# A change to a kernel

A Trainium2 kernel in raw Bass. Each change is traced through the code before it is run; then its result is given, and at the end why.

## The inputs

From the reference program:

~~~python
kernel_name = 'mk_perceiver_d2_seqx_r4_2c201e'
~~~

The reference program's inputs, by name, type and shape:

~~~text
x: float32 [1, 128, 256]
ctx_768: float32 [1, 12544, 192]
L0_xattn_Wq: float32 [256, 512]
L0_xattn_Wk: float32 [192, 512]
L0_xattn_Wv: float32 [192, 512]
L0_xattn_Wo: float32 [512, 256]
L0_xattn_bo: float32 [256]
L0_attn_Wq: float32 [256, 256]
L0_attn_Wk: float32 [256, 256]
L0_attn_Wv: float32 [256, 256]
L0_attn_Wo: float32 [256, 256]
L0_ffn_router_w: float32 [256, 16]
L0_ffn_router_b: float32 [16]
L0_ffn_w_gate: float32 [16, 256, 352]
L0_ffn_w_up: float32 [16, 256, 352]
L0_ffn_w_down: float32 [16, 352, 256]
L0_ffn_sw_gate: float32 [256, 352]
L0_ffn_sw_up: float32 [256, 352]
L0_ffn_sw_down: float32 [352, 256]
L1_xattn_Wq: float32 [256, 256]
L1_xattn_bq: float32 [256]
L1_xattn_Wk: float32 [192, 256]
L1_xattn_bk: float32 [256]
L1_xattn_Wv: float32 [192, 256]
L1_xattn_bv: float32 [256]
L1_xattn_Wo: float32 [256, 256]
L1_xattn_bo: float32 [256]
L1_attn_Wq: float32 [256, 256]
L1_attn_bq: float32 [256]
L1_attn_Wk: float32 [256, 256]
L1_attn_bk: float32 [256]
L1_attn_Wv: float32 [256, 256]
L1_attn_bv: float32 [256]
L1_attn_Wo: float32 [256, 256]
L1_attn_bo: float32 [256]
L1_attn_g1: float32 [256]
L1_attn_be1: float32 [256]
L1_attn_W1: float32 [256, 1024]
L1_attn_b1: float32 [1024]
L1_attn_W2: float32 [1024, 256]
L1_attn_b2: float32 [256]
L1_attn_g2: float32 [256]
L1_attn_be2: float32 [256]
L1_ffn_Wr: float32 [256, 8]
L1_ffn_W1: float32 [8, 256, 1024]
L1_ffn_b1: float32 [8, 1024]
L1_ffn_W2: float32 [8, 1024, 256]
L1_ffn_b2: float32 [8, 256]
~~~

## The kernel

This version passes the check below. Parts that the changes do not touch are left out, as marked.

~~~python
from contextlib import ExitStack
import numpy as np
import concourse.bass as bass
from concourse import mybir
F32 = mybir.dt.float32
F32R = mybir.dt.float32r
U32 = mybir.dt.uint32
BF16 = mybir.dt.bfloat16
ALU = mybir.AluOpType
ACT = mybir.ActivationFunctionType
AX = mybir.AxisListType.X
P = 128
D = 256
DK = 2
C = 192
CB = C - P
# ... lines 17 to 23 left out
HEADS = (8, 16)
# ... lines 25 to 27 left out
F0T = 3
E0 = 16
CAP = 20
W0 = 4 * F0T * P + F0T * D
# ... lines 32 to 36 left out
LOWEST = -3.0e38
def xq_offsets(layer):
    inner = HEADS[layer] * HD[layer]
    nb = inner // P
    at, o = {}, 0
# ... lines 42 to 44 left out
        at[name] = o
# ... lines 46 to 49 left out
CONST = {"ident": 0, "before": 128, "causal": 256, "mask2": 384, "mask8": 386, "iota": 394, "rb": 410, "rw": 426,
         "mask4": 458, "pick": 462, "slot": 464}
CONSTW = 464 + TOPK
# ... lines 53 to 55 left out
LBW = 4376
FFW = DK * 1024 + F1T * D
def perceiver(nc, x_in, ctx_in, xq0_in, xq1_in, const_in, la_in, lb_in, ff_in, ex0_in, ex1_in, b1_in, own_in, b2_in, k_mem, v_mem, out):
    with ExitStack() as stack:
# ... lines 60 to 62 left out
        def sem(name):
            if name not in names:
                names[name] = stack.enter_context(nc.semaphore(name))
            return names[name]
        ps = stack.enter_context(nc.psum_tensor("ps", [P, 8, 512], F32))
# ... lines 68 to 73 left out
        q_la = sb("q_la", [P, 1024], F32R)
        q_b = sb("q_b", [P, 1024], F32R)
# ... lines 76 to 79 left out
        probs = sb("probs", [P, W1])
        wide = sb("wide", [P, W1])
        run = wide[:, 0:2048]
        scr = wide[:, 2048:4096]
        half16 = scr.bitcast(BF16)
        ring = sb("ring", [P, 4 * W0])
        wa = sb("wa", [P, XQ0W])
        wx1 = sb("wx1", [P, XQ1W])
        cst = sb("cst", [P, CONSTW])
        wlb = sb("wlb", [P, LBW])
# ... lines 90 to 99 left out
        ones = sb("ones", [P, CB])
        x = sb("x", [P, D])
        xn = sb("xn", [P, D])
        xt = sb("xt", [P, D])
        ya = sb("ya", [P, D])
        yb = sb("yb", [P, D])
        qt = sb("qt", [P, 512])
        stat = sb("stat", [P, 8, 12])
        sm = sb("sm", [P, 256])
# ... lines 109 to 111 left out
        sel = sb("sel", [E1, 4 * P])
        ident = cst[:, 0:128]
        def pieces(*parts):
            return [t[:, o * 1024:(o + 1) * 1024] for t, n in parts for o in range(n)]
# ... lines 116 to 121 stand in the diff
        own = wa[0:2 * E1, FFW:FFW + 512]
        s_bank = ((0, 1), (0, 1, 3, 7))
        v_bank = (2, 3)
        stage = probs[:, 0:2048]
        kv_sb = run
        q_all = probs[:, 2048:4096]
# ... lines 128 to 137 left out
        def unit_halves(tile, odd, rows=slice(0, CB)):
# ... lines 139 to 141 left out
            def link(ins):
                count[0] += 1
                ins.then_inc(sem(name), 1)
                eng.wait_ge(sem(name), count[0])
# ... lines 146 to 159 left out
        def _(sp):
            sp.dma_start(x[:], x_in).then_inc(sem("x_loaded"), 16)
            sp.dma_start(cst[:], const_in).then_inc(sem("const_loaded"), 16)
            wk0 = XQ0["wk"]
            sp.dma_start(wa[:, 0:wk0], xq0_in[:, 0:wk0]).then_inc(sem("wq0_loaded"), 16)
            sp.dma_start(wa[:, wk0:XQ0W], xq0_in[:, wk0:XQ0W]).then_inc(sem("xq0_loaded"), 16)
# ... lines 166 to 173 left out
            def store_kv(g, slot):
                sp.wait_ge(sem("staged"), 2 * g + 2)
                at = slot * 1024
                sp.dma_start(v_mem[g], stage[:, at:at + 512]).then_inc(sem(f"kv_out{slot}"), 16)
                sp.dma_start(k_mem[g], stage[:, at + 512:at + 1024]).then_inc(sem(f"kv_out{slot}"), 16)
            def load_kv(g, slot, first):
                at = slot * 1024
                if not first:
                    sp.wait_ge(sem("kk"), g - 1)
                sp.dma_start(kv_sb[:, at + 512:at + 1024], k_mem[g]).then_inc(sem(f"k_in{slot}"), 16)
                if not first:
                    sp.wait_ge(sem("v_sb1"), (g - 1) * GT)
                sp.dma_start(kv_sb[:, at:at + 512], v_mem[g]).then_inc(sem(f"v_in{slot}"), 16)
            def max_row(layer):
                sp.wait_ge(sem("max_t"), layer + 1)
                sp.dma_start(scr[CB:CB + 1, 0:HEADS[layer] * P], m_t[0:HEADS[layer], :]).then_inc(sem("max_row"), 16)
# ... lines 190 to 216 left out
            with sp.Fori(1, GROUPS // 2) as i:
                load_kv(2 * i, 0, False)
                load_kv(2 * i + 1, 1, False)
            load_kv(GROUPS - 1, 0, False)
            sp.wait_ge(sem("result"), 1)
            sp.dma_start(out, x[:]).then_inc(sem("stored"), 16)
# ... lines 223 to 230 stand in the diff
                if not first:
                    pool.wait_ge(sem("s1b_0"), (g - 1) * GT * UNITS1[0])
                pool.tensor_tensor(t_e[slot][0:CB, :], raw[slot][0:CB, GK:2 * GK], one[0:CB], ALU.mult)
                pool.tensor_tensor(t_ha[slot][:], raw[slot][:, 0:GK], one, ALU.mult).then_inc(sem("hi0"), 1)
            def split_all(g, slot, first):
# ... lines 236 to 239 left out
                pool.tensor_tensor(t_e[slot][0:CB, :], r[0:CB, GK:2 * GK], one[0:CB], ALU.mult)
                pool.tensor_tensor(t_ha[slot][:], r[:, 0:GK], one, ALU.mult)
                pool.tensor_tensor(t_b[slot][:], r[:, GK:2 * GK], one, ALU.mult).then_inc(sem("part1"), 1)
# ... lines 243 to 246 left out
                pool.tensor_tensor(t_b[slot][CB:P, :], r[CB:P, GK:2 * GK], t_b[slot][CB:P, :].bitcast(F32),
# ... lines 248 to 250 left out
            groups(pool, round_hi)
            pool.wait_ge(sem("shift"), 1)
            pool.dma_start(wlb[:, 0:2048], la_in).then_inc(sem("la_loaded"), 16)
# ... lines 254 to 284 stand in the diff
            load1(2)
            load1(3)
            load1(6, range(2))
# ... lines 288 to 298 left out
        def _(act):
# ... lines 300 to 302 left out
            def keep_half(layer, t, q, first):
                units, depth = UNITS1[layer], DEPTH1[layer]
                if not first:
                    act.wait_ge(sem(f"run{layer}"), t - depth + 1)
                for u in range(units):
                    act.wait_ge(sem(f"s1b_{layer}"), t * units + u + 1)
                    c = (q * units + u) * 512
                    act.copy(half16[:, c:c + 512], ps[:, back_bank(layer, q) + u, :]).then_inc(sem(f"half{layer}"), 1)
# ... lines 311 to 369 left out
            for c in range(4):
                act.wait_ge(sem("logit_a"), c + 1)
                act.activation(run[:, c * 512:(c + 1) * 512], run[:, c * 512:(c + 1) * 512], ACT.Exp)\
                   .then_inc(sem("prob_a"), 1)
            for c in range(4):
                act.wait_ge(sem("pt_psum"), c + 1)
                act.copy(scr[:, c * 512:(c + 1) * 512], ps[:, 2 + c, :]).then_inc(sem("pt"), 1)
# ... lines 377 to 393 stand in the diff
            act.activation(raw[1][:, 0:512], raw[1][:, 0:512], ACT.Exp).then_inc(sem("elu_exp"), 1)
            act.wait_ge(sem("norm_in"), 1)
            act.activation(sm[:, 32:64], sm[:, 0:32], ACT.Sqrt).then_inc(sem("norm_out"), 1)
            root(5)
            act.wait_ge(sem("ff_up"), 1)
            for m in range(F1T):
                last = act.activation(raw[m // 4][:, (m % 4) * P:(m % 4 + 1) * P],
                                      ps[:, m // 4, (m % 4) * P:(m % 4 + 1) * P], ACT.Gelu,
                                      bias=wlb[:, LB["b1"] + m:LB["b1"] + m + 1])
# ... lines 403 to 413 left out
        def _(pe):
# ... lines 415 to 417 left out
            def turn_x(n, k, src, fill=10):
                keep_warm(fill)
                pe.wait_ge(sem("xn"), n + 1)
                pe.transpose(ps[:, 7, 0:128], src[:, 0:128], ident)
                pe.transpose(ps[:, 7, 128:256], src[:, 128:256], ident).then_inc(sem("xt_psum"), 1)
                keep_warm(2)
                pe.wait_ge(sem("xt"), k + 1)
            def mm(o, l, r, k, n, **more):
                return pe.matmul(o, l, r, start=(k == 0), stop=(k == n - 1), **more)
# ... lines 427 to 451 left out
            def keys1(g, slot, first):
# ... lines 453 to 456 left out
                for b in range(2):
                    o = ps[:, 6, b * GK:(b + 1) * GK]
                    ws = slice(b * P, (b + 1) * P)
# ... lines 460 to 477 left out
            def cross(layer):
# ... lines 479 to 485 left out
                def scores1(g, slot, first, after=False):
# ... lines 487 to 493 left out
                    for j in range(GT):
# ... lines 495 to 498 left out
                        for n in range(2 * units):
                            cs = slice(n * 512, (n + 1) * 512)
                            if n >= units:
                                u = n - units
                                o = ps[:, back_bank(layer, q) + u, :]
                                if not (first and t < BACK1[layer]):
                                    pe.wait_ge(sem(f"half{layer}"), (t - BACK1[layer]) * units + u + 1)
# ... lines 506 to 543 left out
                pe.transpose(ps[0:heads, 4, 0:P], sm[:, 0:heads], ident).then_inc(sem("max_psum"), 1)
                def values(t, j, slot, skip):
# ... lines 546 to 553 left out
                    mm(o, t_b[slot][0:CB, ks], wv_lb[:], 4, 5).then_inc(sem("v_psum0"), 1)
# ... lines 555 to 645 left out
            for c in range(4):
                mm(ps[:, 2 + c, :], qt[:, (c // 2) * P:(c // 2 + 1) * P], probs[:, c * 512:(c + 1) * 512], 0, 1)\
                    .then_inc(sem("s_a"), 1)
# ... lines 649 to 660 left out
            last.then_inc(sem("o_a"), 1)
            pe.wait_ge(sem("o_sb"), 1)
            for u in range(4):
                last = pe.transpose(ps[:, 5, u * P:(u + 1) * P], qt[:, u * P:(u + 1) * P], ident)
            last.then_inc(sem("o_t"), 1)
            def project(n, src, w, at):
                keep_warm(4)
                pe.wait_ge(sem("head_out"), n + 1)
                pe.transpose(ps[:, 7, 0:128], src[:, 0:128], ident)
                pe.transpose(ps[:, 7, 128:256], src[:, 128:256], ident).then_inc(sem("head_t_psum"), 1)
                keep_warm(2)
                pe.wait_ge(sem("head_t"), n + 1)
                for k in range(DK):
                    last = mm(ps[:, 5, 0:D], xt[:, k * P:(k + 1) * P], w[:, at + k * D:at + (k + 1) * D], k, DK)
                last.then_inc(sem("y"), 1)
            project(0, yb, wlb, LA["wo"])
            turn_x(2, 2, xn)
# ... lines 678 to 716 stand in the diff
                last = pe.transpose(ps[:, 5, u * P:(u + 1) * P], qt[:, u * P:(u + 1) * P], ident)
            last.then_inc(sem("o_t"), 1)
            project(1, yb, wx1, XQ1["wo"])
            turn_x(4, 4, xn)
            pe.wait_ge(sem("lb_loaded"), 16)
            for i, name in enumerate(("wq", "wk", "wv")):
                for k in range(DK):
                    last = mm(ps[:, i // 2, (i % 2) * D:(i % 2) * D + D], xt[:, k * P:(k + 1) * P],
                              wlb[:, LB[name] + k * D:LB[name] + (k + 1) * D], k, DK)
# ... lines 726 to 728 left out
            for b in range(2):
                mm(ps[:, 2, b * P:(b + 1) * P], qt[:, D + b * P:D + (b + 1) * P], ya[:, b * P:(b + 1) * P], 0, 1)
            for b in range(2):
                last = pe.transpose(ps[:, 3, b * P:(b + 1) * P], qt[:, b * P:(b + 1) * P], ident)
# ... lines 733 to 744 left out
            pe.wait_ge(sem("ff_loaded"), 16)
# ... lines 746 to 757 left out
            for k in range(DK):
                last = mm(ps[:, 6, 0:E1], xt[:, k * P:(k + 1) * P], wlb[:, LB["wr"] + k * E1:LB["wr"] + (k + 1) * E1], k, DK)
            last.then_inc(sem("router"), 1)
            pe.wait_ge(sem("b1_loaded"), 16)
            pe.wait_ge(sem("own_loaded"), 16)
            for i in range(4):
                at = (i % 2) * 2 * P + (i // 2) * P
                pe.matmul(ps[:, i, :], own[:, at:at + P], b1, start=True, stop=False, skip_group_check=True)
            pe.wait_ge(sem("scores_r"), 1)
            pe.transpose(ps[0:E1, 6, 128:256], sm[:, 32:32 + E1], ident).then_inc(sem("scores_t"), 1)
            keep_warm(10, 5)
            pe.wait_ge(sem("picked"), 1)
            pe.transpose(ps[:, 6, 256:256 + E1], sel[:, 3 * P:4 * P], ident[0:E1, 0:E1])
            pe.transpose(ps[:, 6, 256 + E1:256 + 2 * E1], sel[:, 2 * P:3 * P], ident[0:E1, 0:E1]).then_inc(sem("weights_psum"), 1)
            pe.wait_ge(sem("b2_loaded"), 16)
            pe.matmul(ps[:, 7, 0:D], sel[:, 3 * P:4 * P], b2[:], start=True, stop=False, skip_group_check=True)
            pe.wait_ge(sem("taken"), 1)
# ... lines 775 to 785 stand in the diff
            def up1(b):
                for half in range(2):
                    for k in range(DK):
# ... lines 789 to 795 stand in the diff
                    last.then_inc(sem("up1"), 1)
            def turn1(b):
                for half in range(2):
                    pe.wait_ge(sem("gelu1"), 2 * b + half + 1)
# ... lines 800 to 806 stand in the diff
            def down1(b):
                bank = (6, 0)[b]
                for m in range(F1T):
                    if m % 4 == 0:
# ... lines 811 to 817 stand in the diff
                                         start=(m == 0), stop=(m == F1T - 1), skip_group_check=True)
                last.then_inc(sem("down1"), 1)
            def spread1(b):
                pe.wait_ge(sem("out_sb"), b + 1)
# ... lines 822 to 828 stand in the diff
            up1(1)
            turn1(1)
            spread1(0)
# ... lines 832 to 834 left out
        def _(dve):
            link = chain(dve, "dve_step")
            dve.wait_ge(sem("x_loaded"), 16)
            def norm(n, src, dst, eps, scale=None, shift=None):
                link(dve.bn_stats(stat[:, n, 0:6], src[:]))
                link(dve.bn_aggr(stat[:, n, 6:8], stat[:, n, 0:6]))
                dve.tensor_scalar(stat[:, n, 8:9], stat[:, n, 7:8], eps, None, ALU.add).then_inc(sem("var"), 1)
                dve.wait_ge(sem("std"), n + 1)
                link(dve.reciprocal(stat[:, n, 10:11], stat[:, n, 9:10]))
                last = dve.tensor_scalar(dst[:], src[:], stat[:, n, 6:7], stat[:, n, 10:11], ALU.subtract, ALU.mult)
# ... lines 845 to 848 left out
                last.then_inc(sem("xn"), 1)
                dve.wait_ge(sem("xn"), n + 1)
            def take_xt(k):
                dve.wait_ge(sem("xt_psum"), k + 1)
                dve.tensor_copy(xt[:], ps[:, 7, 0:D]).then_inc(sem("xt"), 1)
            def spread(ap, n):
                return ap.unsqueeze(2).to_broadcast([P, ap.shape[1], n])
            def fold():
# ... lines 857 to 859 left out
                clear_maxima(0)
                dve.wait_ge(sem("const_loaded"), 16)
                dve.wait_ge(sem("q_psum"), 1)
                link(dve.tensor_scalar(qt[:], ps[:, 0, :], float(HD[0]) ** -0.5, None, ALU.mult))
                for b in range(4):
                    last = dve.tensor_tensor(
                        scr[:, b * 2 * P:(b + 1) * 2 * P].rearrange("p (h q) -> p h q", h=2),
                        qt[:, b * P:(b + 1) * P].unsqueeze(1).to_broadcast([P, 2, P]),
                        spread(cst[:, CONST["mask2"]:CONST["mask2"] + 2], P), ALU.mult)
                last.then_inc(sem("q_diag"), 1)
                for c in range(2):
# ... lines 871 to 873 left out
                    dve.tensor_copy(q_ha[:, cs], ps[:, b, :])
                    dve.tensor_copy(q_b[:, cs], ps[:, b + 1, :])
                    link(dve.tensor_copy(q_he[0:CB + 1, cs], ps[0:CB + 1, b + 2, :]))
# ... lines 877 to 883 stand in the diff
                                           wx1[:, XQ1["bq"] + u:XQ1["bq"] + u + 1], float(HD[1]) ** -0.5, ALU.add, ALU.mult))
                def diagonal(out, u, rows):
                    n = rows.stop - rows.start
                    return dve.tensor_tensor(
                        out.rearrange("p (h q) -> p h q", h=4), qt[rows, u * P:(u + 1) * P].unsqueeze(1).to_broadcast([n, 4, P]),
                        cst[rows, CONST["mask4"]:CONST["mask4"] + 4].unsqueeze(2).to_broadcast([n, 4, P]), ALU.mult)
                for u in range(UNITS):
                    rows = slice((u % 2) * CB, (u % 2 + 1) * CB)
                    last = diagonal((q_la, q_b)[u // 2][rows, (u % 2) * 512:(u % 2 + 1) * 512], u, rows)
                last.then_inc(sem("q_diag"), 1)
                for u in range(UNITS):
# ... lines 895 to 909 stand in the diff
            def value_los(n, va, vb):
                link(dve.tensor_tensor(wv_la[:, 0:n], va, wv_ha[:, 0:n].bitcast(F32), ALU.subtract))
                link(dve.tensor_tensor(wv_lb[:, 0:n], vb[0:CB, :], wv_hb[0:CB, 0:n].bitcast(F32), ALU.subtract))
            def key_parts():
                ka, kb = wx1[:, XQ1["wka"]:XQ1["wka"] + D], wx1[:, XQ1["wkb"]:XQ1["wkb"] + D]
                two = slice(CB, CB + 2)
# ... lines 916 to 918 left out
                link(dve.tensor_copy(wk_he[0:CB, :], kb[0:CB, :]))
                link(dve.tensor_tensor(wk_la[:], ka, wk_ha[:].bitcast(F32), ALU.subtract))
                link(dve.tensor_tensor(wk_le[0:CB, :], kb[0:CB, :], wk_he[0:CB, :].bitcast(F32), ALU.subtract))
                link(dve.tensor_copy(wk_he[two, :], bk))
                link(dve.tensor_tensor(yb[two, 0:D], bk, wk_he[two, :].bitcast(F32), ALU.subtract))
                link(dve.tensor_scalar(yb[two, 0:D], yb[two, 0:D], cst[two, CONST["pick"] + 1:CONST["pick"] + 2], None, ALU.mult))
                link(dve.scalar_tensor_tensor(wk_le[two, :], wk_he[two, :].bitcast(F32),
                                              cst[two, CONST["pick"]:CONST["pick"] + 1], yb[two, 0:D], ALU.mult, ALU.add))
                link(dve.tensor_copy(wk_he[two, :], wk_le[two, :].bitcast(F32)))
            def cross(layer):
                heads = HEADS[layer]
                units2 = heads // 4
                half = heads * 64
# ... lines 932 to 938 left out
                def maxima(g, slot, first):
                    for j in range(GT):
# ... lines 941 to 949 left out
                        dve.wait_ge(sem(f"half{layer}"), (t + 1) * UNITS1[layer])
                        if not (first and slot == 0 and j == 0):
                            dve.wait_ge(sem(f"run{layer}"), t)
                        dve.tensor_tensor(run16, half16[:, q * half:(q + 1) * half], run16, ALU.max)\
                           .then_inc(sem(f"run{layer}"), 1)
                groups(dve, maxima)
                dve.wait_ge(sem(f"run{layer}"), TILES)
                dve.tensor_copy(run[:, half:2 * half], run16).then_inc(sem("lanes"), 1)
# ... lines 958 to 997 left out
                def keep_keys(g, slot, first):
# ... lines 999 to 1001 left out
                    at = (slice(0, CB), slice(CB, P))
# ... lines 1003 to 1005 left out
                    dve.tensor_copy(unit_halves(kk[slot], 1, at[1]), keys[1]).then_inc(sem("kk_hi"), 1)
# ... lines 1007 to 1013 left out
                def sum_lanes(t, j, first):
                    dve.wait_ge(sem("exp0"), (t + 1) * units2)
                    e = probs[:, j * 2048:j * 2048 + 1024]
                    if first:
                        dve.tensor_copy(run[:, 0:1024], e).then_inc(sem("lsum"), 1)
                    else:
                        dve.wait_ge(sem("lsum"), t)
                        dve.tensor_tensor(run[:, 0:1024], run[:, 0:1024], e, ALU.add).then_inc(sem("lsum"), 1)
# ... lines 1022 to 1034 left out
                if layer == 0:
                    dve.tensor_tensor(q_le[CB:CB + 1, 0:1024], q_he[CB:CB + 1, :].bitcast(F32),
                                      scr[CB:CB + 1, 0:1024], ALU.subtract).then_inc(sem("shift"), 1)
                else:
                    dve.tensor_scalar(q_le[CB:CB + 1, :], scr[CB:CB + 1, :], -1.0, None, ALU.mult).then_inc(sem("shift"), 1)
# ... lines 1040 to 1046 left out
            def add_y(n, bank, bias):
                dve.wait_ge(sem("y"), n + 1)
                link(dve.tensor_tensor(ya[:], ps[:, bank, 0:D], bias, ALU.add))
                dve.tensor_tensor(x[:], x[:], ya[:], ALU.add).then_inc(sem("x_done"), 1)
            def heads_out(n, bank):
                dve.tensor_copy(qt[:], ps[:, bank, :]).then_inc(sem("o_sb"), 1)
# ... lines 1053 to 1057 left out
            def head_t(n):
                dve.wait_ge(sem("head_t_psum"), n + 1)
                dve.tensor_copy(xt[:], ps[:, 7, 0:D]).then_inc(sem("head_t"), 1)
            cross(0)
            for b in range(4):
# ... lines 1063 to 1065 left out
                dve.tensor_tensor(qt[:, bs], ps[:, 4, bs], probs[:, bs], ALU.mult).then_inc(sem("ot"), 1)
            add_y(0, 6, wa[:, XQ0["bo"]:XQ0["bo"] + D])
            dve.wait_ge(sem("x_done"), 1)
# ... lines 1069 to 1089 left out
            for c in range(4):
                dve.wait_ge(sem("s_a"), c + 1)
# ... lines 1092 to 1094 left out
                dve.tensor_tensor(r4, r4, spread(sm[:, 4 * c:4 * c + 4], P), ALU.subtract).then_inc(sem("logit_a"), 1)
            dve.wait_ge(sem("o_a"), 1)
# ... lines 1097 to 1099 left out
            dve.tensor_tensor(x[:], ps[:, 5, 0:D], x[:], ALU.add).then_inc(sem("x_done"), 1)
            dve.wait_ge(sem("x_done"), 2)
# ... lines 1102 to 1117 left out
            link(softmax_small(0, E0, cst[:, CONST["rb"]:CONST["rb"] + E0]))
            pr = sm[:, 32:32 + E0]
# ... lines 1120 to 1122 left out
            iota = cst[:, CONST["iota"]:CONST["iota"] + E0]
            link(dve.tensor_scalar(sm[:, 128:144], iota, sm[:, 120:121], None, ALU.is_equal))
            link(dve.tensor_scalar(sm[:, 144:160], iota, sm[:, 121:122], None, ALU.is_equal))
            dve.tensor_tensor(sm[:, 64:80], sm[:, 128:144], sm[:, 144:160], ALU.add).then_inc(sem("chosen"), 1)
            link(dve.tensor_tensor(sm[:, 51:52], sm[:, 112:113], sm[:, 113:114], ALU.add))
            link(dve.tensor_scalar(sm[:, 52:53], sm[:, 51:52], 1e-9, None, ALU.add))
            link(dve.reciprocal(sm[:, 53:54], sm[:, 52:53]))
            link(dve.tensor_scalar(sm[:, 54:56], sm[:, 112:114], sm[:, 53:54], None, ALU.mult))
            link(dve.tensor_scalar(sm[:, 128:144], sm[:, 128:144], sm[:, 54:55], None, ALU.mult))
            link(dve.scalar_tensor_tensor(sm[:, 160:176], sm[:, 144:160], sm[:, 55:56], sm[:, 128:144], ALU.mult, ALU.add))
# ... lines 1133 to 1165 stand in the diff
            dve.tensor_tensor(yb[:], yb[:], wx1[:, XQ1["bv"]:XQ1["bv"] + D], ALU.add).then_inc(sem("head_out"), 1)
            head_t(1)
            add_y(2, 5, wx1[:, XQ1["bo"]:XQ1["bo"] + D])
            dve.wait_ge(sem("x_done"), 4)
            def lb(name, n=D):
                return wlb[:, LB[name]:LB[name] + n]
            norm(4, x, xn, 1e-5)
            take_xt(4)
            dve.wait_ge(sem("qkv_psum"), 2)
            link(dve.tensor_tensor(qt[:], ps[:, 0, :], lb("bqk", 512), ALU.add))
            link(dve.tensor_tensor(ya[:], ps[:, 1, 0:D], lb("bv"), ALU.add))
            dve.tensor_scalar(raw[1][:, 0:512], qt[:], 0.0, None, ALU.min).then_inc(sem("elu_in"), 1)
            dve.wait_ge(sem("elu_exp"), 1)
            link(dve.tensor_scalar(raw[0][:, 0:512], raw[1][:, 0:512], -1.0, None, ALU.add))
            link(dve.scalar_tensor_tensor(qt[:], qt[:], 0.0, raw[0][:, 0:512], ALU.max, ALU.add))
            link(dve.tensor_tensor(raw[0][:, 0:512], qt[:], qt[:], ALU.mult))
# ... lines 1182 to 1186 left out
            dve.tensor_tensor(qt3, qt3, spread(sm[:, 64:96], 16), ALU.mult).then_inc(sem("unit_qk"), 1)
# ... lines 1188 to 1195 left out
            dve.tensor_copy(yb[:], ps[:, 4, 0:D]).then_inc(sem("lin"), 1)
# ... lines 1197 to 1205 left out
            dve.tensor_tensor(x[:], x[:], ya[:], ALU.add).then_inc(sem("x_done"), 1)
            dve.wait_ge(sem("x_done"), 5)
# ... lines 1208 to 1217 left out
            link(dve.scalar_tensor_tensor(sel[:, 3 * P:4 * P], sel[:, nxt * P:(nxt + 1) * P], 0.0, sel[:, 0:P],
                                          ALU.is_lt, ALU.mult))
            assert nxt == 1
            dve.tensor_scalar(sel[:, 2 * P:3 * P], sel[:, P:2 * P], 0.0, None, ALU.is_lt).then_inc(sem("picked"), 1)
            dve.wait_ge(sem("weights_psum"), 1)
            dve.tensor_copy(sm[:, 80:96], ps[:, 6, 256:272]).then_inc(sem("taken"), 1)
            dve.wait_ge(sem("taken"), 1)
            dve.wait_ge(sem("rank"), 2)
            link(dve.tensor_copy(sm[:, 96:104], ps[:, 6, 272:280]))
            hot3 = one_hot.rearrange("p (e s) -> p e s", e=E1)
# ... lines 1228 to 1239 stand in the diff
                    dve.wait_ge(sem("h_t"), 2 * b + half + 1)
                    if b:
                        dve.wait_ge(sem("down1"), 1)
                    dve.tensor_copy(v_sb[half][:], ps[:, 4 + half, :]).then_inc(sem("ht"), 1)
                dve.wait_ge(sem("down1"), b + 1)
                dve.tensor_copy((ya, xt)[b][:], ps[:, (6, 0)[b], 0:D]).then_inc(sem("out_sb"), 1)
            dve.wait_ge(sem("moe_out"), 1)
            dve.tensor_tensor(x[:], ps[:, 7, 0:D], x[:], ALU.add).then_inc(sem("result"), 1)
# ... lines 1248 to 1252 left out
def twice(w):
    u = w.reshape(w.shape[0], UNITS, 1, CB)
    return np.broadcast_to(u, (w.shape[0], UNITS, 2, CB)).reshape(w.shape[0], -1)
# ... lines 1256 to 1268 left out
    return (np.eye(P, dtype=f), (p[:, None] < p[None, :]).astype(f),
            np.where(p[None, :] > p[:, None], f(-1e30), f(0)).astype(f),
            (p[:, None] // 64 == np.arange(2)[None, :]).astype(f),
            (p[:, None] // 16 == np.arange(8)[None, :]).astype(f),
            np.broadcast_to(np.arange(E0, dtype=f)[None, :], (P, E0))), (
            (p[:, None] % 64 // 16 == np.arange(4)[None, :]).astype(f),
# ... lines 1275 to 1288 left out
    first, last = constants()
# ... lines 1290 to 1306 left out
        "lb_in": np.concatenate([tiles(L1["Wq"]), tiles(L1["Wk"]), tiles(L1["Wv"]), tiles(L1["Wo"]), tiles(a["L1_ffn_Wr"]),
                                 rows(L1["bq"]), rows(L1["bk"]), rows(L1["bv"]), rows(L1["bo"]), rows(L1["g1"]),
                                 rows(L1["be1"]), rows(L1["b2"]), rows(L1["g2"]), rows(L1["be2"]),
                                 L1["b1"].reshape(F1T, P).T], 1),
        "ff_in": np.concatenate([tiles(L1["W1"]), tiles(L1["W2"])], 1),
# ... lines 1312 to 1329 left out
~~~

## The check

Each version is built for the chip and then run in the instruction-level simulator with its race detector on. The run must end, and the outputs must be finite and agree with the reference within bounds. A version can fail by a data race, a semaphore race, a deadlock, NaN or inf, wrong values, a read of memory that it has not written, or a refusal by the build. The simulator fills memory that was never written with NaN and refuses most reads of bytes that still belong to an earlier tile.

## Change 1, to the kernel above

~~~diff
--- before.py
+++ after.py
@@ -116,6 +116,17 @@
         expert1 = [pieces((ring, 4)), pieces((ring[:, W1:2 * W1], 4)), pieces((probs, 4)), pieces((wide, 4)),
                    pieces((ring, 4)), pieces((ring[:, W1:2 * W1], 4)),
                    pieces((wx1, 2), (wlb, 2)), pieces((wa, 4))]
+        places = [ring[:, i * W0:(i + 1) * W0] for i in range(4)] + [
+            wa[:, 0:W0], wa[:, W0:2 * W0], probs[:, 0:W0], wide[:, 0:W0], wlb[:, 0:W0]]
+        place0 = [(e % len(places), e // len(places) + 1) for e in range(E0 + 1)]
+        hot0, gates0, gates0_t = probs[:, W0:W0 + 512], probs[:, W0 + 512:W0 + 1024], probs[:, W0 + 1024:W0 + 1536]
+        tokens0 = wide[:, W0:W0 + 1024]
+        silu0 = [wide[:, W0 + 1024 + i * F0T * P:W0 + 1024 + (i + 1) * F0T * P] for i in range(2)]
+        hid0 = [wlb[:, W0 + i * F0T * P:W0 + (i + 1) * F0T * P] for i in range(2)]
+        hid0_t = [wlb[:, W0 + (2 + i) * F0T * P:W0 + (3 + i) * F0T * P] for i in range(2)]
+        out0 = [probs[:, W0 + 1536:W0 + 1792], yb[:]]
+        def w_sem(e, part):
+            return (f"w{part + 1}_{e}", 32) if e in (4, 5) else (f"w_{e}", 64)
         rest = ring[:, 2 * W1:4 * W0]
         one_hot, gates = rest[:, 0:E1 * TOPK], rest[:, E1 * TOPK:2 * E1 * TOPK]
         b1 = rest[0:2 * E1, 2 * E1 * TOPK:2 * E1 * TOPK + 512]
@@ -223,8 +234,9 @@
             sp.wait_ge(sem("stored"), 16)
         @block.gpsimd
         def _(pool):
-            def load0(e, slot):
-                pool.dma_start(ring[:, slot * W0:(slot + 1) * W0], ex0_in[e]).then_inc(sem(f"ring{slot}"), 16)
+            def load0(e):
+                place = place0[e][0]
+                pool.dma_start(places[place], ex0_in[e]).then_inc(sem(f"place{place}"), 16)
             one = ones[:, 0:1].to_broadcast([P, GK])
             def round_hi(g, slot, first):
                 pool.wait_ge(sem(f"ctx{slot}"), ctx_count(0, slot, g))
@@ -254,31 +266,41 @@
             pool.dma_start(wx1[:], xq1_in).then_inc(sem("xq1_loaded"), 16)
             pool.dma_start(b2[:], b2_in).then_inc(sem("b2_loaded"), 16)
             for e in range(4):
-                load0(e, e)
+                load0(e)
             pool.wait_ge(sem("x_done"), 1)
-            pool.dma_start(wa[:, 0:FFW], ff_in).then_inc(sem("ff_loaded"), 16)
-            pool.dma_start(own, own_in).then_inc(sem("own_loaded"), 16)
+            load0(4)
+            load0(5)
+            pool.wait_ge(sem("s_a"), 4)
+            load0(6)
+            pool.wait_ge(sem("o_a"), 1)
+            load0(7)
             pool.wait_ge(sem("x_done"), 2)
-            pool.dma_start(wlb[:], lb_in).then_inc(sem("lb_loaded"), 16)
-            with pool.Fori(0, 3) as i:
-                for k in range(4):
-                    pool.wait_ge(sem("down0"), 4 * i + k + 1)
-                    load0(4 * i + k + 4, k)
-            pool.wait_ge(sem("down0"), 13)
-            load0(16, 0)
+            load0(8)
+            pool.wait_ge(sem("down_s"), 1)
+            load0(9)
+            pool.wait_ge(sem("down0"), 1)
+            for e in range(10, 14):
+                load0(e)
+            pool.wait_ge(sem("down0"), 2)
+            for e in range(14, E0 + 1):
+                load0(e)
             pool.wait_ge(sem("split0"), GROUPS)
             pool.wait_ge(sem("pv0"), 2 * TILES)
             groups(pool, split_all)
             pool.wait_ge(sem("lanes"), 2)
             for s in range(SLOTS):
                 pool.memset(ke[s][CB:CB + 1, :].bitcast(F32), 1.0).then_inc(sem("ke_ones"), 1)
-            pool.wait_ge(sem("down0"), E0 + 1)
             pool.wait_ge(sem("shift"), 2)
+            pool.wait_ge(sem("down0"), 4)
+            pool.wait_ge(sem("x_done"), 3)
+            pool.dma_start(wlb[:], lb_in).then_inc(sem("lb_loaded"), 16)
+            pool.dma_start(wa[:, 0:FFW], ff_in).then_inc(sem("ff_loaded"), 16)
+            pool.dma_start(own, own_in).then_inc(sem("own_loaded"), 16)
             pool.dma_start(b1, b1_in).then_inc(sem("b1_loaded"), 16)
             def load1(e, some=range(4)):
                 for i in some:
                     pool.dma_start(expert1[e][i], ex1_in[e, :, i * 1024:(i + 1) * 1024])\
-                        .then_inc(sem(f"w{1 + i // 2}_{e}"), 16)
+                        .then_inc(sem(w_sem(e, i // 2)[0]), 16)
             load1(0)
             load1(1)
             pool.wait_ge(sem("x_done"), 4)
@@ -377,17 +399,14 @@
             root(2)
             act.wait_ge(sem("logit_r"), 1)
             act.activation(sm[:, 16:32], sm[:, 0:16], ACT.Exp).then_inc(sem("prob_r"), 1)
-            def silu(e, par):
-                act.wait_ge(sem("up0"), e + 1)
-                if not (isinstance(e, int) and e < 2):
-                    act.wait_ge(sem("hid0"), e - 1)
-                act.activation(probs[:, par * 1024:par * 1024 + 384], ps[:, par, 0:384], ACT.Silu)\
-                   .then_inc(sem("silu"), 1)
-            for e in range(5):
-                silu(e, e % 2)
-            with act.Fori(1, 4) as i:
-                for k in range(1, 5):
-                    silu(4 * i + k, k % 2)
+            act.wait_ge(sem("up_s"), 1)
+            act.activation(silu0[0], ps[:, 0, 0:F0T * P], ACT.Silu).then_inc(sem("silu_s"), 1)
+            for b in range(4):
+                act.wait_ge(sem("up0"), b + 1)
+                act.wait_ge(sem("hid_s"), 1)
+                if b >= 2:
+                    act.wait_ge(sem("hid0"), b - 1)
+                act.activation(silu0[b % 2], ps[:, 2 + 2 * (b % 2), 0:F0T * P], ACT.Silu).then_inc(sem("silu"), 1)
             cross(1)
             root(4)
             act.wait_ge(sem("elu_in"), 1)
@@ -678,39 +697,87 @@
             for k in range(DK):
                 last = mm(ps[:, 6, 0:E0], xt[:, k * P:(k + 1) * P], cst[:, CONST["rw"] + k * E0:CONST["rw"] + (k + 1) * E0], k, DK)
             last.then_inc(sem("router"), 1)
-            def up0(e, slot, par):
-                first = isinstance(e, int)
-                pe.wait_ge(sem(f"ring{slot}"), 16 * (e // 4 + 1) if first else 4 * (e - slot) + 16)
-                if not (first and e < 2):
-                    pe.wait_ge(sem("hid0"), e - 1)
-                w = ring[:, slot * W0:(slot + 1) * W0]
-                for i in range(2):
-                    for m in range(F0T):
-                        for k in range(DK):
-                            c = (i * DK + k) * F0T * P + m * P
-                            last = mm(ps[:, 2 * i + par, m * P:(m + 1) * P], w[:, c:c + P], xt[:, k * P:(k + 1) * P], k, DK)
-                last.then_inc(sem("up0"), 1)
-            def down0(e, slot, par):
-                pe.wait_ge(sem("hid0"), e + 1)
-                if not (isinstance(e, int) and e < 2):
-                    pe.wait_ge(sem("acc0"), e - 1)
-                w = ring[:, slot * W0 + 4 * F0T * P:(slot + 1) * W0]
+            F0P = F0T * P
+            def weights0(e):
+                place, loads = place0[e]
+                pe.wait_ge(sem(f"place{place}"), 16 * loads)
+                return places[place]
+            w = weights0(0)
+            for i in range(2):
                 for m in range(F0T):
-                    last = mm(ps[:, 4 + par, 0:D], probs[:, 2048 + par * 1024 + m * P:2048 + par * 1024 + (m + 1) * P],
-                              w[:, m * D:(m + 1) * D], m, F0T)
-                last.then_inc(sem("down0"), 1)
-            up0(0, 0, 0)
+                    for k in range(DK):
+                        c = (i * DK + k) * F0P + m * P
+                        last = mm(ps[:, i, m * P:(m + 1) * P], w[:, c:c + P], xt[:, k * P:(k + 1) * P], k, DK)
+            last.then_inc(sem("up_s"), 1)
             pe.wait_ge(sem("chosen"), 1)
             pe.matmul(ps[:, 6, 32:32 + E0], cst[:, CONST["before"]:CONST["before"] + P], sm[:, 64:64 + E0],
                       start=True, stop=True).then_inc(sem("rank"), 1)
-            for e in range(1, 5):
-                up0(e, e % 4, e % 2)
-                down0(e - 1, (e - 1) % 4, (e - 1) % 2)
-            with pe.Fori(1, 4) as i:
-                for k in range(1, 5):
-                    up0(4 * i + k, k % 4, k % 2)
-                    down0(4 * i + k - 1, (k - 1) % 4, (k - 1) % 2)
-            down0(E0, 0, 0)
+            pe.wait_ge(sem("hid_s"), 1)
+            for m in range(F0T):
+                last = pe.matmul(ps[:, 7, 0:D], qt[:, m * P:(m + 1) * P], w[:, 4 * F0P + m * D:4 * F0P + (m + 1) * D],
+                                 start=(m == 0), stop=False, skip_group_check=True)
+            last.then_inc(sem("down_s"), 1)
+            pe.wait_ge(sem("one_hot"), 1)
+            for k in range(DK):
+                last = mm(ps[:, 4 + k, :], xn[:, k * P:(k + 1) * P], hot0, 0, 1)
+            last.then_inc(sem("gathered"), 1)
+            pe.wait_ge(sem("gates"), 1)
+            for b in range(4):
+                last = pe.transpose(ps[:, 0, b * P:(b + 1) * P], gates0[:, b * P:(b + 1) * P], ident)
+            last.then_inc(sem("gates_t"), 1)
+            def up0(b):
+                if b >= 2:
+                    pe.wait_ge(sem("hid0"), b - 1)
+                ws = [weights0(1 + 4 * b + c) for c in range(4)]
+                for i in range(2):
+                    for k in range(DK):
+                        for c in range(4):
+                            at = k * 512 + (4 * b + c) * 32
+                            last = pe.matmul(ps[32 * c:32 * c + 32, 2 + 2 * (b % 2) + i, 0:F0P], tokens0[:, at:at + 32],
+                                             ws[c][:, (i * DK + k) * F0P:(i * DK + k + 1) * F0P], start=(k == 0),
+                                             stop=(k == DK - 1), skip_group_check=True)
+                last.then_inc(sem("up0"), 1)
+            def turn0(b):
+                pe.wait_ge(sem("hid0"), b + 1)
+                if b >= 2:
+                    pe.wait_ge(sem("ht0"), b - 1)
+                else:
+                    pe.wait_ge(sem("gates_sb"), 1)
+                for m in range(F0T):
+                    last = pe.transpose(ps[:, b % 2, m * P:(m + 1) * P], hid0[b % 2][:, m * P:(m + 1) * P], ident)
+                last.then_inc(sem("h0_t"), 1)
+            def down0(b):
+                pe.wait_ge(sem("ht0"), b + 1)
+                if b:
+                    pe.wait_ge(sem("out0"), b)
+                for m in range(F0T):
+                    for c in range(4):
+                        w = places[place0[1 + 4 * b + c][0]]
+                        last = pe.matmul(ps[32 * c:32 * c + 32, 6, 0:D], hid0_t[b % 2][:, m * P + 32 * c:m * P + 32 * c + 32],
+                                         w[:, 4 * F0P + m * D:4 * F0P + (m + 1) * D], start=(m == 0), stop=(m == F0T - 1),
+                                         skip_group_check=True)
+                last.then_inc(sem("down0"), 1)
+            def spread0(b):
+                pe.wait_ge(sem("out0"), b + 1)
+                pe.matmul(ps[:, 7, 0:D], gates0_t[:, b * P:(b + 1) * P], out0[b % 2], start=False, stop=(b == 3),
+                          skip_group_check=True).then_inc(sem("spread0"), 1)
+            pe.wait_ge(sem("tokens"), 1)
+            up0(0)
+            up0(1)
+            turn0(0)
+            down0(0)
+            turn0(1)
+            spread0(0)
+            down0(1)
+            up0(2)
+            spread0(1)
+            turn0(2)
+            down0(2)
+            up0(3)
+            spread0(2)
+            turn0(3)
+            down0(3)
+            spread0(3)
             cross(1)
             pe.wait_ge(sem("o_sb"), 2)
             for u in range(4):
@@ -775,11 +842,11 @@
             pe.matmul(ps[:, 6, 272:272 + E1], cst[:, CONST["before"]:CONST["before"] + P], sm[:, 88:96], start=True,
                       stop=True).then_inc(sem("rank"), 1)
             keep_warm(3, 5)
-            pe.wait_ge(sem("one_hot"), 1)
+            pe.wait_ge(sem("one_hot"), 2)
             for k in range(DK):
                 last = mm(ps[:, 4, k * D:(k + 1) * D], xn[:, k * P:(k + 1) * P], one_hot, 0, 1)
             last.then_inc(sem("gathered"), 1)
-            pe.wait_ge(sem("gates"), 1)
+            pe.wait_ge(sem("gates"), 2)
             for b in range(2):
                 last = pe.transpose(ps[:, 5, b * P:(b + 1) * P], gates[:, b * P:(b + 1) * P], ident)
             last.then_inc(sem("gates_t"), 1)
@@ -789,7 +856,7 @@
                         for c in range(4):
                             e = 4 * b + c
                             if half == 0 and k == 0:
-                                pe.wait_ge(sem(f"w1_{e}"), 32)
+                                pe.wait_ge(sem(w_sem(e, 0)[0]), w_sem(e, 0)[1])
                             last = pe.matmul(ps[32 * c:32 * c + 32, 2 * b + half, :], qt[:, k * D + e * TOPK:k * D + (e + 1) * TOPK],
                                              expert1[e][k][:, half * 512:(half + 1) * 512], start=False, stop=(k == DK - 1),
                                              skip_group_check=True)
@@ -800,7 +867,7 @@
                     if b:
                         pe.wait_ge(sem("ht"), half + 1)
                     elif half:
-                        pe.wait_ge(sem("gates_sb"), 1)
+                        pe.wait_ge(sem("gates_sb"), 2)
                     for m in range(4):
                         last = pe.transpose(ps[:, 4 + half, m * P:(m + 1) * P], raw[half][:, m * P:(m + 1) * P], ident)
                     last.then_inc(sem("h_t"), 1)
@@ -811,7 +878,7 @@
                         pe.wait_ge(sem("ht"), 2 * b + m // 4 + 1)
                     for c in range(4):
                         if m == 0:
-                            pe.wait_ge(sem(f"w2_{4 * b + c}"), 32)
+                            pe.wait_ge(sem(w_sem(4 * b + c, 1)[0]), w_sem(4 * b + c, 1)[1])
                         last = pe.matmul(ps[32 * c:32 * c + 32, bank, 0:D],
                                          v_sb[m // 4][:, (m % 4) * P + 32 * c:(m % 4) * P + 32 * c + 32],
                                          expert1[4 * b + c][2 + m // 4][:, (m % 4) * D:(m % 4 + 1) * D],
@@ -822,7 +889,7 @@
                 last = pe.matmul(ps[:, 7, 0:D], yb[:, b * P:(b + 1) * P], (ya, xt)[b][:], start=False, stop=(b == 1),
                                  skip_group_check=True)
                 return last
-            pe.wait_ge(sem("tokens"), 1)
+            pe.wait_ge(sem("tokens"), 2)
             up1(0)
             turn1(0)
             down1(0)
@@ -877,7 +944,17 @@
                     dve.tensor_tensor(q_la[:, cs], ps[:, b, :], q_ha[:, cs].bitcast(F32), ALU.subtract)
                     dve.tensor_tensor(q_le[0:CB, cs], ps[0:CB, b + 2, :], q_he[0:CB, cs].bitcast(F32), ALU.subtract)\
                        .then_inc(sem("q_chunk"), 1)
+            def clear1():
+                for q in (q_la, q_b):
+                    dve.memset(q[CB:P, 0:512].bitcast(F32), 0.0)
+                    dve.memset(q[0:CB, 512:1024].bitcast(F32), 0.0)
+                clear_maxima(1)
+            def clear_maxima(layer):
+                half = HEADS[layer] * 64
+                dve.memset(run[:, 0:half], LOWEST)
+                link(dve.memset(half16[:, 2048:2048 + half], LOWEST))
             def queries1():
+                clear1()
                 dve.wait_ge(sem("q_psum"), 2)
                 for u in range(UNITS):
                     link(dve.tensor_scalar(qt[:, u * P:(u + 1) * P], ps[:, 0, u * P:(u + 1) * P],
@@ -895,15 +972,6 @@
                     last = diagonal(q_all[:, u * 512:(u + 1) * 512], u, slice(0, P))
                 last.then_inc(sem("q_all"), 1)
                 dve.wait_ge(sem("q_all"), 1)
-            def clear1():
-                for q in (q_la, q_b):
-                    dve.memset(q[CB:P, 0:512].bitcast(F32), 0.0)
-                    dve.memset(q[0:CB, 512:1024].bitcast(F32), 0.0)
-                clear_maxima(1)
-            def clear_maxima(layer):
-                half = HEADS[layer] * 64
-                dve.memset(run[:, 0:half], LOWEST)
-                link(dve.memset(half16[:, 2048:2048 + half], LOWEST))
             def value_his(n, va, vb):
                 link(dve.tensor_copy(wv_ha[:, 0:n], va))
                 link(dve.tensor_copy(wv_hb[:, 0:n], vb))
@@ -1133,33 +1201,52 @@
             dve.wait_ge(sem("rank"), 1)
             link(dve.scalar_tensor_tensor(sm[:, 176:192], ps[:, 6, 32:32 + E0], float(CAP), sm[:, 160:176],
                                           ALU.is_lt, ALU.mult))
-            def hidden0(e, par):
-                dve.wait_ge(sem("silu"), e + 1)
-                if not (isinstance(e, int) and e < 2):
-                    dve.wait_ge(sem("down0"), e - 1)
-                dve.tensor_tensor(probs[:, 2048 + par * 1024:2048 + par * 1024 + 384], ps[:, 2 + par, 0:384],
-                                  probs[:, par * 1024:par * 1024 + 384], ALU.mult).then_inc(sem("hid0"), 1)
-            def sum0(e, par):
-                dve.wait_ge(sem("down0"), e + 1)
-                if isinstance(e, int) and e == 0:
-                    dve.tensor_tensor(ya[:], ps[:, 4, 0:D], xn[:], ALU.add).then_inc(sem("acc0"), 1)
-                    return
-                dve.wait_ge(sem("acc0"), e)
-                w = sm[:, 175 + e:176 + e] if isinstance(e, int) else sm[:, bass.ds(e + 175, 1)]
-                dve.scalar_tensor_tensor(ya[:], ps[:, 4 + par, 0:D], w, ya[:], ALU.mult, ALU.add)\
-                   .then_inc(sem("acc0"), 1)
-            hidden0(0, 0)
-            clear1()
-            for e in range(1, 5):
-                hidden0(e, e % 2)
-                sum0(e - 1, (e - 1) % 2)
-            with dve.Fori(1, 4) as i:
-                for k in range(1, 5):
-                    hidden0(4 * i + k, k % 2)
-                    sum0(4 * i + k - 1, (k - 1) % 2)
-            sum0(E0, 0)
-            dve.wait_ge(sem("acc0"), E0 + 1)
-            dve.tensor_tensor(x[:], x[:], ya[:], ALU.add).then_inc(sem("x_done"), 1)
+            link(dve.tensor_copy(sm[:, 192:208], ps[:, 6, 32:32 + E0]))
+            link(dve.scalar_tensor_tensor(sm[:, 208:224], sm[:, 192:208], float(CAP), sm[:, 64:80], ALU.is_lt, ALU.mult))
+            dve.wait_ge(sem("silu_s"), 1)
+            dve.tensor_tensor(qt[:, 0:F0T * P], ps[:, 1, 0:F0T * P], silu0[0], ALU.mult).then_inc(sem("hid_s"), 1)
+            hot3 = hot0.rearrange("p (e s) -> p e s", e=E0)
+            slots = cst[:, CONST["slot"]:CONST["slot"] + 32].unsqueeze(1).to_broadcast([P, E0, 32])
+            link(dve.tensor_tensor(hot3, slots, spread(sm[:, 192:208], 32), ALU.is_equal))
+            dve.tensor_tensor(hot3, hot3, spread(sm[:, 208:224], 32), ALU.mult).then_inc(sem("one_hot"), 1)
+            dve.wait_ge(sem("one_hot"), 1)
+            dve.tensor_tensor(gates0.rearrange("p (e s) -> p e s", e=E0), hot3, spread(sm[:, 176:192], 32), ALU.mult)\
+               .then_inc(sem("gates"), 1)
+            dve.wait_ge(sem("gathered"), 1)
+            dve.tensor_copy(tokens0, ps[:, 4:6, :].rearrange("p b n -> p (b n)")).then_inc(sem("tokens"), 1)
+            dve.wait_ge(sem("gates_t"), 1)
+            dve.tensor_copy(gates0_t, ps[:, 0, :]).then_inc(sem("gates_sb"), 1)
+            def hidden0(b):
+                dve.wait_ge(sem("silu"), b + 1)
+                if b >= 2:
+                    dve.wait_ge(sem("h0_t"), b - 1)
+                dve.tensor_tensor(hid0[b % 2], ps[:, 3 + 2 * (b % 2), 0:F0T * P], silu0[b % 2], ALU.mult)\
+                   .then_inc(sem("hid0"), 1)
+            def turned0(b):
+                dve.wait_ge(sem("h0_t"), b + 1)
+                if b >= 2:
+                    dve.wait_ge(sem("down0"), b - 1)
+                dve.tensor_copy(hid0_t[b % 2], ps[:, b % 2, 0:F0T * P]).then_inc(sem("ht0"), 1)
+            def keep_out0(b):
+                dve.wait_ge(sem("down0"), b + 1)
+                if b >= 2:
+                    dve.wait_ge(sem("spread0"), b - 1)
+                dve.tensor_copy(out0[b % 2], ps[:, 6, 0:D]).then_inc(sem("out0"), 1)
+            hidden0(0)
+            hidden0(1)
+            turned0(0)
+            keep_out0(0)
+            turned0(1)
+            keep_out0(1)
+            hidden0(2)
+            turned0(2)
+            keep_out0(2)
+            hidden0(3)
+            turned0(3)
+            keep_out0(3)
+            link(dve.tensor_tensor(x[:], x[:], xn[:], ALU.add))
+            dve.wait_ge(sem("spread0"), 4)
+            dve.tensor_tensor(x[:], ps[:, 7, 0:D], x[:], ALU.add).then_inc(sem("x_done"), 1)
             dve.wait_ge(sem("x_done"), 3)
             cross(1)
             link(heads_out(1, 4))
@@ -1228,12 +1315,12 @@
             slots = cst[:, CONST["slot"]:CONST["slot"] + TOPK].unsqueeze(1).to_broadcast([P, E1, TOPK])
             link(dve.tensor_tensor(hot3, slots, spread(sm[:, 96:104], TOPK), ALU.is_equal))
             dve.tensor_tensor(hot3, hot3, spread(sm[:, 88:96], TOPK), ALU.mult).then_inc(sem("one_hot"), 1)
-            dve.wait_ge(sem("one_hot"), 1)
+            dve.wait_ge(sem("one_hot"), 2)
             dve.tensor_tensor(gates.rearrange("p (e s) -> p e s", e=E1), hot3, spread(sm[:, 80:88], TOPK), ALU.mult)\
                .then_inc(sem("gates"), 1)
-            dve.wait_ge(sem("gathered"), 1)
+            dve.wait_ge(sem("gathered"), 2)
             dve.tensor_copy(qt[:], ps[:, 4, :]).then_inc(sem("tokens"), 1)
-            dve.wait_ge(sem("gates_t"), 1)
+            dve.wait_ge(sem("gates_t"), 2)
             dve.tensor_copy(yb[:], ps[:, 5, 0:D]).then_inc(sem("gates_sb"), 1)
             for b in range(2):
                 for half in range(2):
~~~

### Trace

1. The hunks, in order:
- Views: `places` (four ring, two `wa`, one each in `probs`, `wide`, `wlb`), `hot0`, `gates0`, `gates0_t`, `tokens0`, `silu0`, `hid0`, `hid0_t`, `out0`, `w_sem`.
- Pool: `load0(e)` goes to `place0[e]` on `place0..8`. The `lb`, `ff` and `own` loads move behind `shift` 2, `down0` 4, `x_done` 3. `load1` uses `w_e` or `w1_e`/`w2_e`.
- ACT: one shared silu, then four batched ones.
- PE: shared expert, gather, gate transposes, `up0/turn0/down0/spread0`, banks 0-7. Layer-1 waits go up by one, and weight waits use `w_sem`.
- DVE: `clear1` moves into `queries1`; new slot masks and batch steps; layer-1 waits go up.

2. Sizes. W0 = 4·3·128 + 3·256 = 2304. `wide` and `probs` are 4096 wide (four 1024 pieces). `out0[0]` ends at 2304+1792 = 4096, and `silu0[1]` at 2304+1024+768 = 4096. `hid0_t[1]` ends at 2304+4·384 = 3840, below LBW 4376. `places[5]` ends at 4608. FFW = 2048+8·256 = 4096, and `own` already ends at 4608 in `wa`. `slot:slot+32` needs TOPK = 32: `up1` fills 32 partitions from a TOPK-wide lhsT, so TOPK is 32 and CONSTW covers the read. All fit.

3. First loads: is each place free? Places 4 and 5 follow `x_done` 1, which follows `add_y(0, ...)`, the last printed reader of layer 0's `wa`. The load of place 5 also covers `wa[16:128, 4096:4608]`, which the old `ff` and `own` loads did not; no printed line reads its old contents later. Place 6 follows `s_a` 4: the printed score matmuls read `probs[:, 0:2048]` up to c=3, and each increments on completion.

4. Place 7 overwrites `run` after `o_a` 1. Could DVE still sum exponentials there? Lines 1097-1099 and `heads_out` are partly left out. The printed `heads_out` starts by copying PSUM into `qt`, and PE transposes `qt`; `o_a` is on the last value matmul, after the `pt` copies out of the transposes. No printed line reads `run` after that. Place 8 follows `x_done` 2, the guard under which the old code overwrote all of `wlb`.

5. Second loads. Expert 9 goes to place 0 after `down_s`, the last use of the shared expert. Experts 10-13 take places 1-4 after `down0` 1, and batch 0 reads experts 1-4 there. Experts 14-16 take places 5-7 after `down0` 2, and batch 1 read experts 5-8 in places 5-8. Batch 2 reads 9-12 in places 0-3, batch 3 reads 13-16 in places 4-7, waiting for 32. The second DMA of a place starts only after PE has passed its first wait, so 16 and 32 are each met by one set of increments.

6. Shared expert. Banks 0 and 1 are written, then `up_s`. ACT reads bank 0 and DVE, after `silu_s`, reads bank 1 into `qt`. PE waits `hid_s`, then starts bank 7 with `start=(m == 0)`. Gate transposes into bank 0 follow that wait, so ACT has left bank 0. Rank in bank 6 is read by DVE before `hid_s`.

7. Gather. `sm[:, 192:208]` holds rank and `sm[:, 208:224]` is chosen·(rank<20). `hot0` is slot==rank times that, so slots 20-31 are zero. `xn` chunks as lhsT and `hot0` as rhs put features on partitions, columns e·32+s, in banks 4 and 5. DVE copies both banks into `tokens0`; the Trainium skill states that trn2 can read several PSUM banks in one instruction. `up0` reads `k * 512 + (4 * b + c) * 32`, which matches. Is bank 4 overwritten by `up0(1)` too early? PE waits `tokens` 1 first.

8. Batches. b=0 uses banks 2,3; b=1 uses 4,5; b=2 waits `hid0` 1, b=3 waits `hid0` 2. `hid0` follows `silu`, so ACT's read is over as well. The four c outputs start at partitions 0,32,64,96 and each begins with `start`; the Trainium skill says the bits are cleared per bank and written quadrant, so the four groups do not clear one another.

9. Buffers. `silu0[0]` is reused by b=0 after `hid_s`, by b=2 after `hid0` 1. `hid0` reuse waits `h0_t` b-1; `hid0_t` reuse waits `down0` b-1; `out0` reuse waits `spread0` b-1. Banks 0 and 1 for `turn0` wait `gates_sb`, then `ht0` b-1. Bank 6 waits `out0` b. Each names the batch two back, or one back for bank 6.

10. Deadlock by hand. PE: up 0, up 1, turn 0, down 0 (DVE `turned0(0)`), turn 1, spread 0 (`out0` 1), down 1, up 2 (Pool released by `down0` 1), spread 1. DVE: `keep_out0(1)`, `hidden0(2)` (ACT released by `up0` 3). PE: turn 2, down 2, up 3 (Pool passed `down0` 2), spread 2, turn 3, down 3, spread 3. DVE `keep_out0(3)` needs `spread0` 2, already issued. No cycle.

11. Bank 7 accumulates from `down_s` to four spreads and is then read for `x`. Could `keep_warm` at the head of PE's layer-1 cross hit it? Its body is left out, but `turn_x` runs `keep_warm(2)` between `xt_psum` and DVE's read of bank 7, so a default of bank 7 would already conflict. The sum is x + xn + shared + gated experts, as before; expert 1+4b+c meets gates column 4b+c, like the old `sm[:, 175+e]`.

12. Moved `clear1`. It now runs on DVE after `x_done` 3, so the weights in `wide` and `silu0` are finished. It precedes the query writes and ends in a `link`; the diagonal writes are disjoint quarters. `clear_maxima` is defined in the same function before calls to `cross`. Values survive.

13. Late loads. `lb`, `ff`, `own` follow `x_done` 3, after every `spread0`; PE waits on their semaphores only after `cross(1)`, whose `shift` 2 comes earlier. `b1` in ring follows too.

14. Layer-1 counters: `one_hot`, `gates`, `gathered`, `gates_t`, `gates_sb`, `tokens` each get exactly one earlier increment, and every printed wait is raised. `w_e` at 64 needs all four pieces. Experts 4 and 5 keep separate halves because their places hold experts 0 and 1. Expert 6 gets two pieces at once; the other two are in left-out Pool lines, so that order is not shown, though nothing printed makes them depend on `up1(1)`.

15. Weighing: no printed line fails. The riskiest access is the place-7 load over `run`, closed by `pool.wait_ge(sem("o_a"), 1)`. Left-out Pool and attention lines keep some risk. The forecast is a pass.

Verdict before the run: it passes the check (chance of passing: 75 in 100).

### Result

The version passed the check.

## Why change 1 passed

A near version deadlocked:

~~~text
DeadlockException: Deadlock detected!
simulate(): machine quiescent with 43 timeline(s) still parked — deadlock:
  core 0 I-1763: parked on SemWait { wait: SyncWait { sync_type: semaphore, id: 130, ant_name: Some("place1"), wait_mode: sem_ge_imm, wait_value: Some(32), wait_reg: None }, receive_overhead_ns: 29 }
  core 0 I-289: parked on SemWait { wait: SyncWait { sync_type: semaphore, id: 142, ant_name: Some("down0"), wait_mode: sem_ge_imm, wait_value: Some(1), wait_reg: None }, receive_overhead_ns: 8 }
[cut]
~~~

From that version to this one (the hunks that bear on the fault; one other is left out):

~~~diff
--- before.py
+++ after.py
@@ -117,7 +117,7 @@
                    pieces((ring, 4)), pieces((ring[:, W1:2 * W1], 4)),
                    pieces((wx1, 2), (wlb, 2)), pieces((wa, 4))]
-        places = [ring[:, i * W0:(i + 1) * W0] for i in range(4)] + [probs[:, 0:W0], wide[:, 0:W0], wlb[:, 0:W0]]
-        place0 = [(0, 1), (1, 1), (2, 1), (3, 1), (4, 1), (5, 1), (6, 1), (0, 2), (1, 2), (2, 2), (3, 2), (4, 2),
-                  (5, 2), (6, 2), (0, 3), (1, 3), (2, 3)]
+        places = [ring[:, i * W0:(i + 1) * W0] for i in range(4)] + [
+            wa[:, 0:W0], wa[:, W0:2 * W0], probs[:, 0:W0], wide[:, 0:W0], wlb[:, 0:W0]]
+        place0 = [(e % len(places), e // len(places) + 1) for e in range(E0 + 1)]
         hot0, gates0, gates0_t = probs[:, W0:W0 + 512], probs[:, W0 + 512:W0 + 1024], probs[:, W0 + 1024:W0 + 1536]
         tokens0 = wide[:, W0:W0 + 1024]
@@ -269,18 +269,20 @@
                 load0(e)
             pool.wait_ge(sem("x_done"), 1)
-            pool.dma_start(wa[:, 0:FFW], ff_in).then_inc(sem("ff_loaded"), 16)
-            pool.dma_start(own, own_in).then_inc(sem("own_loaded"), 16)
+            load0(4)
+            load0(5)
             pool.wait_ge(sem("s_a"), 4)
-            load0(4)
+            load0(6)
             pool.wait_ge(sem("o_a"), 1)
-            load0(5)
+            load0(7)
             pool.wait_ge(sem("x_done"), 2)
-            load0(6)
+            load0(8)
             pool.wait_ge(sem("down_s"), 1)
-            load0(7)
-            for batch in range(3):
-                pool.wait_ge(sem("down0"), batch + 1)
-                for e in ((8, 9, 10, 11), (12, 13, 14, 15), (16,))[batch]:
-                    load0(e)
+            load0(9)
+            pool.wait_ge(sem("down0"), 1)
+            for e in range(10, 14):
+                load0(e)
+            pool.wait_ge(sem("down0"), 2)
+            for e in range(14, E0 + 1):
+                load0(e)
             pool.wait_ge(sem("split0"), GROUPS)
             pool.wait_ge(sem("pv0"), 2 * TILES)
@@ -763,14 +767,14 @@
             turn0(0)
             down0(0)
+            turn0(1)
+            spread0(0)
+            down0(1)
             up0(2)
-            spread0(0)
-            turn0(1)
-            down0(1)
-            up0(3)
             spread0(1)
             turn0(2)
             down0(2)
+            up0(3)
+            spread0(2)
             turn0(3)
-            spread0(2)
             down0(3)
             spread0(3)
@@ -1233,10 +1237,10 @@
             turned0(0)
             keep_out0(0)
-            hidden0(2)
             turned0(1)
             keep_out0(1)
-            hidden0(3)
+            hidden0(2)
             turned0(2)
             keep_out0(2)
+            hidden0(3)
             turned0(3)
             keep_out0(3)
~~~

The easiest place to break was the order on PE: `up0(0)` and `up0(1)` both stand before `down0(0)`, so experts 1 to 8 must be loaded with no help from `down0`.

Nine `places` with `place0 = [(e % len(places), ...)]` do that. Experts 0 to 8 are first loads, and the last wait before `load0(8)` in Pool's order is `x_done` 2; no printed wait before it is on `down0`. Later, `up0(2)` needs experts 9 to 12 (`down_s`, then `down0` 1), and `up0(3)` needs 13 to 16 (`down0` 1 and 2). `down0(0)` and `down0(1)` precede both.

The near version had seven places, with expert 8 at `(1, 2)`. `up0(1)` therefore waited for `place1` at 32, while Pool loaded expert 8 only after `down0` 1, which PE issues after `up0(1)`. The two parked waits, `place1` 32 and `down0` 1, are that cycle.

By its code, two more cycles lay behind it (not run). `up0(2)` needed expert 12, held until `down0` 2, before `down0(1)`. `up0(3)` needed expert 16, held until `down0` 3, before `down0(2)`. The new PE order, the matching DVE order and the earlier load groups remove them.

The rule comes from the code: each engine runs its waits in program order. The message confirms the first cycle.

On a chip. No chip run of this version is shown, and a pass in the simulator leaves that open.

The trace in hindsight. The forecast was right. Step 10 decides, with step 5's load groups: it releases `up0(2)` and `up0(3)` by `down0` 1 and 2. It passes `up 1` without naming that expert 8 must be a first load; steps 4 and 5 supply the pieces, load 8 after `x_done` 2 and place 8, but do not join them.

Step 3 checks `probs` only to column 2048, while place 6 ends at 2304.

Steps 4, 11 and 14 lean on left-out lines (the value matmuls, `keep_warm`, the rest of expert 6); step 11's remark on a default bank is a guess. The pass settles these for the simulator only.

To carry over. When weights rotate through a fixed number of places and one engine computes ahead, check that every load needed before the first releasing increment is a first load, then do the same for each later batch in that engine's program order.
